# Start-up reordering: V projections of blocks 3 and 4 moved into the output bank, with matching changes to the PE, DVE, SP and Pool prologues

A Trainium2 kernel in raw Bass, reviewed for correctness before it was run.

## The reference

~~~python
import numpy as np
import jax
import jax.numpy as jnp
def _softmax(x, axis=-1):
    return jax.nn.softmax(x, axis=axis)
def _gelu(x):
    return jax.nn.gelu(x, approximate=True)
def _silu(x):
    return jax.nn.silu(x)
def _sigmoid(x):
    return jax.nn.sigmoid(x)
def _layernorm(x, axis=-1, eps=1e-05):
    m = jnp.mean(x, axis=axis, keepdims=True)
    v = jnp.var(x, axis=axis, keepdims=True)
    return (x - m) / jnp.sqrt(v + eps)
def _scatter_add(tgt, idx, src, axis=0):
    return tgt.at[idx].add(src)
def _segment_sum(src, seg, n):
    return jax.ops.segment_sum(src, seg, n)
kernel_name = 'mk_seq_postln_d1_jaxref_r4_80ed1f'
def setup_inputs(seed: int=0):
    np.random.seed(seed)
    _w = jnp.asarray
    def _L0_attn_setup():
        import jax, jax.numpy as jnp
        import numpy as np
        N_HEADS = 16
        WINDOW = 128
        EPS = 1e-06
        NEG_INF = -1e+30
        def _l2norm(t):
            n = jnp.sqrt(jnp.sum(t * t, axis=-1, keepdims=True))
            return t / jnp.maximum(n, EPS)
        key = jax.random.key(seed)
        ks = jax.random.split(key, 5)
        B, T, D = (2, 512, 256)
        scale = 1.0 / np.sqrt(D)
        return {'x': jax.random.normal(ks[0], (B, T, D), dtype=jnp.float32), 'Wq': jax.random.normal(ks[1], (D, D), dtype=jnp.float32) * scale, 'Wk': jax.random.normal(ks[2], (D, D), dtype=jnp.float32) * scale, 'Wv': jax.random.normal(ks[3], (D, D), dtype=jnp.float32) * scale, 'Wo': jax.random.normal(ks[4], (D, D), dtype=jnp.float32) * scale}
    _L0_attn_in = _L0_attn_setup()
    def _L0_ffn_setup():
        import jax, jax.numpy as jnp
        import numpy as np
        def _binarize(w):
            alpha = jax.lax.stop_gradient(jnp.mean(jnp.abs(w), axis=1, keepdims=True))
            bw = alpha * jnp.sign(w)
            return w + jax.lax.stop_gradient(bw - w)
        key = jax.random.key(seed)
        k1, k2, k3, k4, k5 = jax.random.split(key, 5)
        D, H = (256, 1024)
        x = jax.random.normal(k1, (64, 196, D), dtype=jnp.float32)
        w1 = jax.random.normal(k2, (H, D), dtype=jnp.float32) * 0.02
        b1 = jax.random.normal(k3, (H,), dtype=jnp.float32) * 0.02
        w2 = jax.random.normal(k4, (D, H), dtype=jnp.float32) * 0.02
        b2 = jax.random.normal(k5, (D,), dtype=jnp.float32) * 0.02
        return {'x': x, 'w1': w1, 'b1': b1, 'w2': w2, 'b2': b2}
    _L0_ffn_in = _L0_ffn_setup()
    _d = {'L0_attn_x': _L0_attn_in['x'], 'L0_attn_Wq': _L0_attn_in['Wq'], 'L0_attn_Wk': _L0_attn_in['Wk'], 'L0_attn_Wv': _L0_attn_in['Wv'], 'L0_attn_Wo': _L0_attn_in['Wo'], 'L0_ffn_w1': _L0_ffn_in['w1'], 'L0_ffn_b1': _L0_ffn_in['b1'], 'L0_ffn_w2': _L0_ffn_in['w2'], 'L0_ffn_b2': _L0_ffn_in['b2']}
    _x0 = _d['L0_attn_x']
    _d['L0_attn_x'] = jax.random.normal(jax.random.fold_in(jax.random.key(seed), 1), (1, 4096, 256), dtype=_x0.dtype)
    del _x0
    return _d
def reference(L0_attn_x, L0_attn_Wq, L0_attn_Wk, L0_attn_Wv, L0_attn_Wo, L0_ffn_w1, L0_ffn_b1, L0_ffn_w2, L0_ffn_b2):
    def _L0_attn_ref(x, Wq, Wk, Wv, Wo):
        import jax, jax.numpy as jnp
        import numpy as np
        N_HEADS = 16
        WINDOW = 128
        EPS = 1e-06
        NEG_INF = -1e+30
        def _l2norm(t):
            n = jnp.sqrt(jnp.sum(t * t, axis=-1, keepdims=True))
            return t / jnp.maximum(n, EPS)
        B, T, D = x.shape
        H, hd = (N_HEADS, D // N_HEADS)
        def proj(W):
            return jnp.einsum('btd,ed->bte', x, W).reshape(B, T, H, hd).transpose(0, 2, 1, 3)
        q = _l2norm(proj(Wq))
        k = _l2norm(proj(Wk))
        v = proj(Wv)
        attn = jnp.einsum('bhqd,bhkd->bhqk', q, k)
        pos = jnp.arange(T)
        rel = pos[None, :] - pos[:, None]
        mask = (rel < 0) | (rel >= WINDOW)
        base = jnp.linspace(0.0, 1.0, H, dtype=x.dtype)
        slopes = jnp.power(jnp.asarray(2.0, x.dtype), -(8.0 * base))
        alibi = -jnp.abs(rel).astype(x.dtype)[None, :, :] * slopes[:, None, None]
        bias = jnp.where(mask[None, :, :], jnp.asarray(NEG_INF, x.dtype), alibi)
        attn = jax.nn.softmax(attn + bias[None], axis=-1)
        out = jnp.einsum('bhqk,bhkd->bhqd', attn, v)
        out = out.transpose(0, 2, 1, 3).reshape(B, T, D)
        return jnp.einsum('btd,ed->bte', out, Wo)
    def _L0_ffn_ref(x, w1, b1, w2, b2):
        import jax, jax.numpy as jnp
        import numpy as np
        def _binarize(w):
            alpha = jax.lax.stop_gradient(jnp.mean(jnp.abs(w), axis=1, keepdims=True))
            bw = alpha * jnp.sign(w)
            return w + jax.lax.stop_gradient(bw - w)
        bw1 = _binarize(w1)
        h = jnp.einsum('bsd,hd->bsh', x, bw1) + b1
        h = jax.nn.gelu(h, approximate=False)
        bw2 = _binarize(w2)
        out = jnp.einsum('bsh,dh->bsd', h, bw2) + b2
        return out
    x = L0_attn_x
    x = _layernorm(x + _L0_attn_ref(x, L0_attn_Wq, L0_attn_Wk, L0_attn_Wv, L0_attn_Wo), axis=-1)
    x = _layernorm(x + _L0_ffn_ref(x, L0_ffn_w1, L0_ffn_b1, L0_ffn_w2, L0_ffn_b2), axis=-1)
    return x
_drawn_inputs = setup_inputs
def setup_inputs(seed=0):
    import zlib
    import numpy as np
    out = dict(_drawn_inputs(seed))
    spreads = {}
    factors = {'L0_ffn_b1': 8.0, 'L0_ffn_b2': 2.923}
    for name, (base, spread) in spreads.items():
        noise = np.random.default_rng([zlib.crc32(name.encode()), seed]).standard_normal(out[name].shape)
        drawn = base * np.exp(spread * noise) if base else spread * noise
        out[name] = jnp.asarray(drawn.astype(out[name].dtype))
    for name, factor in factors.items():
        out[name] = (out[name] * factor).astype(out[name].dtype)
    return out
~~~

## The kernel before

This version passed the check below.

Parts that the change does not touch are left out, as marked.

~~~python
import math
from contextlib import ExitStack
import numpy as np
import concourse.bass as bass
from concourse import mybir
F32 = mybir.dt.float32
F16 = mybir.dt.float16
I32 = mybir.dt.int32
ALU = mybir.AluOpType
ACT = mybir.ActivationFunctionType
AX = mybir.AxisListType
P = 128
D = 256
DC = D // P
T = 4096
NB = T // P
H = 16
HD = D // H
XS = 4
CH = 4
NC = H // CH
HID = 1024
HC = HID // P
GB = 4
NG = NB // GB
LATE = 7
Y_SCALE = 2.0 ** 11
NORM_EPS = 1e-6
LN_EPS = 1e-5
QK_SCALE = 2.0 ** 10
FADE_ZERO = 72
SLOPES = [2.0 ** (-8.0 * h / (H - 1)) for h in range(H)]
NORM_OPS = 6
WARM = 8
HEAD = 3
OWN_AT, NEAR_AT = (2, 3, 4, 5), (0, 1)
def head_of(c, hp, t):
    return CH * c + 2 * t + hp
SLOTS = [head_of(c, hp, t) for c in range(NC) for hp in range(2) for t in range(2)]
WO_SLOTS = [SLOTS[CH * (2 * half + k) + m] for k in range(DC) for m in range(CH) for half in range(2)]
def slope_parts(h):
    slope = float(np.float32(SLOPES[h]))
    unit = 2.0 ** (math.floor(math.log2(slope)) - 14)
    high = math.floor(slope / unit) * unit
    return high, slope - high
HIDDEN_BANKS = (2, 3, 4, 5, 6, 2, 3, 4, 7, 5, 6, 2, 3, 4, 7, 5)
FIRST_BANKS = (0, 2, 3, 4, 5, 6, 2, 3)
FIRST_BY_ACT = tuple(range(HC))
def hidden_bank(n, k, par):
    return FIRST_BANKS[k] if isinstance(n, int) and n == 0 else HIDDEN_BANKS[par * HC + k]
def high_count(n, k):
    if isinstance(n, int) and n == 0:
        return FIRST_BY_ACT.index(k) + 1
    return len(FIRST_BY_ACT) + n * HC - HC + k + 1
def bank_age(at):
    before = HIDDEN_BANKS + HIDDEN_BANKS[:at]
    return next(n for n in range(1, len(before) + 1) if before[-n] == HIDDEN_BANKS[at])
def count(sem_engine, sem, value):
    if isinstance(value, int) and value <= 0:
        return
    sem_engine.wait_ge(sem, value)
def norm_base(i, next3):
    return (i + 3) * NORM_OPS if next3 else NB * NORM_OPS + (i - NB + 3) * (NORM_OPS - 1) - 1
def norm_columns(next3, ln):
    return slice(0 if next3 else 2 * H, 2 * H + 1 if ln else 2 * H)
def build(nc, x, xT, wqkvT, woT, w1, w1T, b1c, w2T, b2, out):
    with ExitStack() as ctx:
        def sb(name, shape, dt=F32):
            return ctx.enter_context(nc.sbuf_tensor(name, shape, dt))
        def sem(name):
            return ctx.enter_context(nc.semaphore(name))
# ... lines 72 to 119 left out
               for at in (w12[:], prob[:, NEAR_AT[0]:NEAR_AT[1] + 1].rearrange("p s h q -> p s (h q)"))]
        bound = sb("bound", [P, HC])
        abs_bias = sb("abs_bias", [P, HC])
        bound1 = sb("bound1", [P, 1])
        bound_max = sb("bound_max", [1, 1])
        h_scale = sb("h_scale", [P, 1])
        h_unscale = sb("h_unscale", [P, 1])
        z = sb("z", [P, GB, D])
        resid_group = resid[:].rearrange("p (g b) d -> p g b d", b=GB)
        zstats = sb("zstats", [P, 6])
        last_stats = sb("last_stats", [P, 2, 6])
        zmv = sb("zmv", [P, 2, GB, 2])
        zrstd = sb("zrstd", [P, 2, GB])
        shift = sb("shift", [P, 2 * GB])
        fifth_shift = sb("fifth_shift", [P, 2])
        eps = sb("eps", [P, 1])
        ps = ctx.enter_context(nc.psum_tensor("ps", [P, 8, 512], F32))
        QK, VO, SC, OT = (0, 2), 1, 3, 7
        first_values = (ps[:, VO, 0:D], ps[:, OT, 0:D], ps[:, OT, D:2 * D])
        rden_in_psum = ps[:, VO, D + 192:D + 192 + H]
        late_rden = ps[:, VO, 0:H]
        parts_in_psum = tuple(ps[:, VO, D + 64 * n:D + 64 * n + 2 * H + 1] for n in range(3))
        def in_psum(i, next3):
            return next3 and (not isinstance(i, int) or i > -HEAD)
        def root_parts(i, next3):
            return parts_in_psum if in_psum(i, next3) else (half[:], nt_a[:], nt_b[:])
        ZBANKS, LAST_ZBANKS = (0, 1, 0, 1), (0, 1, 2, 3)
        LAST_HALVES = 3, 4
        turned_at, bound_at, mean_at = ps[0:1, VO, D:D + P], ps[:, VO, D + P:D + P + 1], ps[:, VO, 0:D]
        x_in = [sem(f"x_in_{n}") for n in range(XS)]
        wqk_in = [sem(f"wqk_in_{k}") for k in range(DC)]
        wv_in, wo_in = sem("wv_in"), sem("wo_in")
        first_resid = [sem("first_resid_pair"), sem("second_resid_pair")]
        w2_in, w1t_in, bias_in = sem("w2_in"), sem("w1t_in"), sem("bias_in")
        w1_in = sem("w1_in")
        consts = sem("consts")
        id_zero, idx_made, layout = sem("id_zero"), sem("idx_made"), sem("layout")
        id_made = sem("id_made")
        fade_made = sem("fade_made")
        qkproj_done, sq_done, ss_done, newton, qkn_done = (
            sem(n) for n in ("qkproj_done", "sq_done", "ss_done", "newton", "qkn_done"))
        first_high, first_low = sem("first_high"), sem("first_low")
        hi_done, lo_done, parts_ready = sem("hi_done"), sem("lo_done"), sem("parts_ready")
        qk_in = [sem("qk_in_even"), sem("qk_in_odd")]
        v_done, v_ready = sem("v_done"), sem("v_ready")
        s_done, exp_done, cut_ready = sem("s_done"), sem("exp_done"), sem("cut_ready")
        pv_done, sums_turned = sem("pv_done"), sem("sums_turned")
# ... lines 167 to 189 left out
        def _(sp):
            def load_block(n, slot):
                count(sp, v_done, n - XS + 1)
                sp.dma_start(xt[:, slot], xT[n]).then_inc(x_in[slot], 16)
                sp.dma_start(resid[:, n, :], x[n]).then_inc(x_in[slot], 16)
            def turn_parts(n, s):
                scored, doubled = (n - 2) * NC, n + 1
                if not isinstance(n, int):
                    scored, doubled = sp.to_reg(scored), sp.to_reg(doubled)
                sp.wait_ge(wv_in, 16)
                count(sp, s_done, scored)
                if isinstance(n, int) and n < HEAD:
                    sp.wait_ge(first_low, n + 1)
                sp.wait_ge(parts_ready, doubled)
                sp.dma_start_transpose(qkT[:, :, s, :],
                                       parts[:, s % 2].rearrange("p h a d -> p (h a d)")).then_inc(qk_in[s % 2], 16)
            sp.dma_start(wqkv[:, 0, 0:2 * D], wqkvT[:, 0, 0:2 * D]).then_inc(wqk_in[0], 16)
            for n in range(1, XS):
                sp.dma_start(xt[:, n], xT[n]).then_inc(x_in[n], 16)
            sp.dma_start(wqkv[:, :, 2 * D:3 * D], wqkvT[:, :, 2 * D:3 * D]).then_inc(wv_in, 16)
            sp.dma_start(w2_t, w2T).then_inc(w2_in, 16)
            for n in range(HEAD):
                load_block(XS + n, n)
                turn_parts(n, n)
            sp.dma_start(wo[:], woT).then_inc(wo_in, 16)
            turn_parts(3, 3)
            for n in range(2):
                sp.dma_start(resid[:, n, :], x[n]).then_inc(first_resid[0], 16)
            turn_parts(XS, 0)
            load_block(XS + 3, 3)
            for n in range(2, XS):
                sp.dma_start(resid[:, n, :], x[n]).then_inc(first_resid[1], 16)
            load_block(2 * XS, 0)
            for s in range(1, XS):
                turn_parts(XS + s, s)
                load_block(2 * XS + s, s)
            with sp.Fori(0, NB // XS - 5) as t:
                for s in range(XS):
                    turn_parts(t * XS + 2 * XS + s, s)
                    load_block(t * XS + 3 * XS + s, s)
            for dst, src in ((bias1, b1c), (bias2, b2)):
                sp.dma_start(dst[:], src).then_inc(bias_in, 16)
            for s in range(XS):
                cols = slice(s * HID // XS, s * HID // XS + HID // XS)
                turn_parts(NB - 3 * XS + s, s)
                load_block(NB - 2 * XS + s, s)
                sp.dma_start(w1_t[:, :, cols], w1T[:, :, cols]).then_inc(w1t_in, 16)
            for s in range(XS):
                rows = slice(s * HC // XS, s * HC // XS + HC // XS)
                turn_parts(NB - 2 * XS + s, s)
                load_block(NB - XS + s, s)
                sp.dma_start(w1_nat[:, rows, :], w1[:, rows, :]).then_inc(w1_in, 16)
            def turn_y(n, par):
                low, used = n * GB + GB, n * HC - HC
                if not isinstance(n, int):
                    low, used = sp.to_reg(low), sp.to_reg(used)
                sp.wait_ge(wv_in, 16)
# ... lines 247 to 277 left out
        def _(pe):
            def scores(i, c, par, slot, both):
                turned, taken = 8 * (i - par) + 16, i * NC + c - 1
                if not isinstance(i, int):
# ... lines 282 to 289 left out
                for t in range(2):
                    for hp in range(2):
                        row = slice(64 * hp, 64 * hp + 64)
                        queries = qkT[row, 2 * c + t]
                        for half, (first, last) in enumerate(windows):
# ... lines 295 to 300 left out
                            mm = nc.tensor.matmul(ps[keys, SC + 2 * (c % 2) + hp, 2 * P * t + first:2 * P * t + last],
                                                  qkT[row, H // 2 + 2 * c + t, slot, keys], moving,
                                                  start=True, stop=True)
                mm.then_inc(s_done, 1)
            def weighted_sum(q, c, slot, near=True, added_at=0):
                if c == 0:
                    pe.wait_ge(v_ready, q + 2 if near else NB)
                    count(pe, sums_turned, q)
                if c == added_at:
                    count(pe, resid_done, q - 1 if not isinstance(q, int) or q < NB - 2 else 0)
                if c % 2 == 0:
                    if near:
                        pe.wait_ge(cut_ready, (q + 1) * (NC // 2) + c // 2 + 1)
                    else:
                        pe.wait_ge(own_cut, c // 2 + 1)
                for n in range(2 if near else 1):
                    for m in range(CH):
                        if n == 0:
                            v, p = faded[:, 0, slot, CH * c + m, :], prob[:, OWN_AT[slot], CH * c + m, :]
                        else:
                            v, p = faded[:, 1, (slot + 1) % XS, CH * c + m, :], prob[:, NEAR_AT[(slot + 1) % 2], CH * c + m, :]
                        mm = nc.tensor.matmul(ps[32 * m:32 * m + HD + 1, OT, P * c:P * c + P], v, p,
                                              start=(n == 0), stop=(n == 1 or not near))
                if c == NC - 1:
                    mm.then_inc(pv_done, 1)
            def project_qk(n, slot):
                pe.wait_ge(x_in[slot], (n - slot) * (32 // XS) + 16)
                count(pe, qkn_done, n - 1)
                for k in range(DC):
                    mm = nc.tensor.matmul(ps[:, QK[slot % 2], :], xt[:, slot, k, :], wqkv[:, k, 0:2 * D],
                                          start=(k == 0), stop=(k == DC - 1))
                mm.then_inc(qkproj_done, 1)
            def first_value(n):
                pe.wait_ge(x_in[n], 16)
                for k in range(DC):
                    mm = nc.tensor.matmul(first_values[n], xt[:, n, k, :], wqkv[:, k, 2 * D:3 * D],
                                          start=(k == 0), stop=(k == DC - 1))
                mm.then_inc(v_done, 1)
            def project_v(n, slot, ahead=0):
                count(pe, v_ready, n)
                if not isinstance(n, int) or n < NB - 1:
                    pe.wait_ge(newton, norm_base(n - 2 + ahead, True) + NORM_OPS)
                count(pe, onorm_done, n - 3)
                for k in range(DC):
                    mm = nc.tensor.matmul(ps[:, VO, 0:D], xt[:, slot, k, :], wqkv[:, k, 2 * D:3 * D],
                                          start=(k == 0), stop=(k == DC - 1))
                mm.then_inc(v_done, 1)
            def project_out(q, par):
                pe.wait_ge(ot_ready, q + 1)
                pe.wait_ge(sums_turned, q + 2)
                for k in range(DC):
                    mm = nc.tensor.matmul(ps[:, OT, D * par:D * par + D], oT[:, par, k, :], wo[:, k, :],
                                          start=(k == 0), stop=(k == DC - 1))
                mm.then_inc(wo_done, 1)
            def project_late(q):
                pe.wait_ge(ot_ready, q + 1)
                pe.wait_ge(v_ready, NB)
                count(pe, resid_done, q if q > NB - 4 else 0)
                for k in range(DC):
                    mm = nc.tensor.matmul(ps[:, VO, D:2 * D], oT[:, q % 2, k, :], wo[:, k, :],
                                          start=(k == 0), stop=(k == DC - 1))
                mm.then_inc(wo_done, 1)
            def step(i, slot, out=True, pv=True, next1=True, next3=True, both=True, early=False,
                     amid=None, before_values=None, behind=None):
                par = slot % 2
                scores(i, 0, par, slot, both)
                scores(i, 1, par, slot, both)
                if amid:
                    amid()
# ... lines 370 to 383 left out
                if pv:
                    for c in range(NC):
                        weighted_sum(i - 2, c, (slot - 2) % XS)
            def keep_warm(times, bank):
                for n in range(times):
                    nc.tensor.matmul(ps[:, bank, 0:P], mean_ones[:], mean_ones[:], start=True, stop=True)
            pe.wait_ge(layout, 1)
            keep_warm(WARM, QK[1])
            for k in range(DC):
                pe.wait_ge(wqk_in[k], 16)
                pe.wait_ge(x_in[0], 16)
                mm = nc.tensor.matmul(ps[:, QK[0], :], xt[:, 0, k, :], wqkv[:, k, 0:2 * D], start=(k == 0), stop=(k == DC - 1))
            mm.then_inc(qkproj_done, 1)
            project_qk(1, 1)
            pe.wait_ge(wv_in, 16)
            first_value(0)
            project_qk(2, 2)
            pe.wait_ge(consts, 1)
            first_value(1)
            project_qk(3, 3)
            first_value(2)
            pe.wait_ge(consts, 2)
            for i in range(2):
                for c in (0, 1):
                    scores(i, c, i, i, i > 0)
                project_qk(i + 4, i)
                for c in (2, 3):
                    scores(i, c, i, i, i > 0)
            for c in (0, 1):
                scores(2, c, 0, 2, True)
            project_qk(6, 2)
            for c in (2, 3):
                scores(2, c, 0, 2, True)
            project_v(3, 3, ahead=1)
            for c in range(NC):
                weighted_sum(0, c, 0)
            for c in (0, 1):
                scores(3, c, 1, 3, True)
            project_v(4, 0, ahead=1)
            for c in (2, 3):
                scores(3, c, 1, 3, True)
            for c in range(NC):
                weighted_sum(1, c, 1)
            pe.wait_ge(wo_in, 16)
            with pe.Fori(0, (NB - 12) // XS) as t:
                for n in range(XS):
                    step(t * XS + 4 + n, n)
            def turn_bound():
                pe.wait_ge(bound_done, 1)
                pe.wait_ge(v_ready, NB)
                pe.wait_ge(onorm_done, NB - 3)
                nc.tensor.transpose(turned_at, bound1[:], id32[:]).then_inc(bound_turned, 1)
            def spread_bound():
                pe.wait_ge(bound_max_done, 1)
                nc.tensor.matmul(bound_at, mean_ones[0:1, :], bound_max[:], start=True, stop=True).then_inc(bound_all, 1)
            def hidden(n, k, par):
                bank = hidden_bank(n, k, par)
                if isinstance(n, int) and n == 0:
                    pe.wait_ge(sgn_ready, 3 + k // 2)
                    if k < 2:
                        pe.wait_ge(qkn_done, NB - 1 + k)
                    elif k < 6:
                        pe.wait_ge(exp_done, NB * NC - (k < 4))
                    else:
                        pe.wait_ge(hlo_done, FIRST_BANKS.index(bank) + 1)
                elif isinstance(n, int) and n == 1:
                    used = FIRST_BANKS + HIDDEN_BANKS[HC:HC + k]
                    if bank in used:
                        pe.wait_ge(hlo_done, max(at for at, b in enumerate(used) if b == bank) + 1)
                    else:
                        pe.wait_ge(sums_turned, NB)
                else:
                    pe.wait_ge(hlo_done, n * HC + k - bank_age(par * HC + k) + 1)
                if k == 0:
                    pe.wait_ge(y_in[par], (n - par) * 8 + 16)
                for m, (a, c) in enumerate((a, c) for a in range(2) for c in range(DC)):
                    mm = nc.tensor.matmul(ps[:, bank, :], sgn1[:, c, P * k:P * k + P], yT[:, par, a, c, :, :],
                                          start=(m == 0), stop=(m == 2 * DC - 1))
                mm.then_inc(h_done, 1)
            def means():
                pe.wait_ge(w2_summed, 4)
                pe.wait_ge(abs_done, 6)
                nc.tensor.matmul(mean_at, mean_ones[:], w2_sum[:], start=True, stop=True).then_inc(means_done, 1)
            def second(g, b, par, banks=ZBANKS):
                if b < 2 or banks is ZBANKS:
# ... lines 469 to 475 left out
                for m, (a, k) in enumerate((a, k) for a in range(2) for k in range(HC)):
# ... lines 477 to 480 left out
                    mm = nc.tensor.matmul(ps[:, banks[b], 0:D], hid[par][:, a, k, P * b:P * b + P], sgn2[:, k, :],
                                          start=(m == 0), stop=(m == 2 * HC - 1))
                mm.then_inc(ffn2_done, 1)
            def group_step(g, par):
                for b in range(GB):
# ... lines 486 to 545 left out
            for n in range(2):
                for m, (a, k) in enumerate((a, k) for a in range(2) for k in range(HC)):
                    mm = nc.tensor.matmul(ps[:, LAST_HALVES[n], 0:P], hid[1][:, a, k, P * (GB - 1):P * GB],
                                          sgn2[:, k, P * n:P * n + P], start=(m == 0), stop=(m == 2 * HC - 1))
                mm.then_inc(ffn2_done, 1)
        @block.scalar
        def _(act):
            def squares(n, par):
                act.wait_ge(qkproj_done, n + 1)
                count(act, ss_done, n)
                nc.scalar.activation(sq[:], ps[:, QK[par], :], ACT.Square, scale=1.0 / QK_SCALE).then_inc(sq_done, 1)
            def root(half_, ln_, y, done, base, seeded):
                act.wait_ge(done, base + seeded)
                nc.scalar.activation(ln_, half_, ACT.Ln, scale=-2.0).then_inc(done, 1)
                act.wait_ge(done, base + seeded + 1)
                nc.scalar.activation(y, ln_, ACT.Exp, scale=-0.5).then_inc(done, 1)
            def high_halves(n, par, first=False):
                act.wait_ge(qkn_done, n + 1)
                count(act, qk_in[par], 8 * (n - 2 - par) + 16 if not isinstance(n, int) or n >= 2 else 0)
# ... lines 565 to 578 left out
            def exps(i, c, slot, both=True):
                own, near = OWN_AT[slot], NEAR_AT[slot % 2]
                at = slice(near, own + 1, own - near)
                act.wait_ge(s_done, i * NC + c + 1)
                if c == 0:
                    count(act, pv_done, i - 2)
# ... lines 585 to 591 left out
                nc.scalar.activation(to, scored, ACT.Exp, scale=QK_SCALE ** -2).then_inc(exp_done, 1)
            def step(i, slot, next2=True, next3=True, ln=True, before_rows=None, amid=None, tail=None):
                par = slot % 2
                exps(i, 0, slot)
# ... lines 596 to 621 left out
            def signs1(quarter):
                cols = slice(quarter * HID // GB, quarter * HID // GB + HID // GB)
                act.wait_ge(w1t_in, 16 * XS)
                nc.scalar.activation(sgn1[:, :, cols], w1_t[:, :, cols], ACT.Sign).then_inc(sgn_ready, 1)
            act.dma_start(xt[:, 0], xT[0]).then_inc(x_in[0], 16)
            act.dma_start(wqkv[:, 1, 0:2 * D], wqkvT[:, 1, 0:2 * D]).then_inc(wqk_in[1], 16)
            nc.scalar.preload_act_table_set("natural_log_exp_and_others")
            act.wait_ge(layout, 4)
# ... lines 630 to 727 left out
        def _(dve):
# ... lines 729 to 738 left out
            def turn_sums(q):
                dve.wait_ge(pv_done, q + 1)
                count(dve, onorm_done, q)
                nc.vector.transpose(turned[:].rearrange("p b d -> p (b d)"), ps[:, OT, :]).then_inc(sums_turned, 1)
            def scale_sums(q, par):
                to = late_rden if isinstance(q, int) and q >= NB - 3 else rden_in_psum
                dve.wait_ge(sums_turned, q + 1)
                nc.vector.reciprocal(to, turned[:, :, HD]).then_inc(rden_done, 1)
                dve.wait_ge(rden_done, q + 1)
# ... lines 748 to 760 left out
            def add_output(q, par=0, late=False):
                if isinstance(q, int) and q == 0:
                    dve.wait_ge(first_resid[0], 16 * 2)
                dve.wait_ge(wo_done, q + 1)
                added = ps[:, VO, D:2 * D] if late else ps[:, OT, D * par:D * par + D]
                nc.vector.tensor_tensor(resid[:, q, :], resid[:, q, :], added, ALU.add).then_inc(resid_done, 1)
            def row_stats(n, to):
                dve.wait_ge(consts, 2)
                dve.wait_ge(resid_done, n + 1)
                count(dve, aggr_done, n)
                nc.vector.bn_stats(stats[:], resid[:, n, :]).then_inc(stats_done, 1)
                dve.wait_ge(consts, 2)
                dve.wait_ge(stats_done, n + 1)
                count(dve, y_done, n if to is mv else 0)
                nc.vector.bn_aggr(to[:], stats[:]).then_inc(aggr_done, 1)
            def double(n, par):
                dve.wait_ge(lo_done, n + 1)
                nc.vector.tensor_copy(parts[:, par, 0:H, 2:4, :],
                                      parts[:, par, 0:H, 0:2, :]).then_inc(parts_ready, 1)
            def split_keys(n):
                dve.wait_ge(hi_done, n + 1)
                par = n % 2
                nc.vector.tensor_tensor(parts[:, par, H:2 * H, 2:4, :],
                                        qkn[:, par, D:2 * D].rearrange("p (h d) -> p h d", d=HD).unsqueeze(2).to_broadcast(
                                            [P, H, 2, HD]),
                                        parts[:, par, H:2 * H, 0:2, :], ALU.subtract).then_inc(first_low, 1)
                double(n, par)
            def fade_values(n, slot):
                first = isinstance(n, int) and n < HEAD
                dve.wait_ge(v_done, HEAD if first else n + 1)
                count(dve, pv_done, n - 3)
                v = (first_values[n] if first else ps[:, VO, 0:D]).rearrange("p (h d) -> p h d", d=HD)
                nc.vector.tensor_tensor(faded[:, :, slot, :, 0:HD], v.unsqueeze(1).to_broadcast([P, 2, H, HD]),
                                        fade[:].unsqueeze(3).to_broadcast([P, 2, H, HD]), ALU.mult).then_inc(v_ready, 1)
            def sums_of(n):
                base = norm_base(n - 3, True)
                dve.wait_ge(sq_done, n + 1)
                count(dve, newton, base - NORM_OPS + 1)
                nc.vector.tensor_reduce(ss[:], sq[:].rearrange("p (h d) -> p h d", d=HD), AX.X, ALU.add).then_inc(ss_done, 1)
            def seeds_of(n, ln):
                to = root_parts(n - 3, True)[0]
                if ln:
                    dve.wait_ge(aggr_done, n - 6)
                    rsqrt_seed(mv[:, 1:2], to[:, 2 * H:2 * H + 1], LN_EPS, ALU.add, ln_seed, Y_SCALE)
                dve.wait_ge(ss_done, n + 1)
                count(dve, qkn_done, n)
                if ln:
                    dve.wait_ge(ln_seed, n - 6)
                rsqrt_seed(ss[:], to[:, 0:2 * H], (NORM_EPS / QK_SCALE) ** 2, ALU.max, newton)
            def round_of(i, next3, ln):
                cols = norm_columns(next3, ln)
                rsqrt_round(*(part[:, cols] for part in root_parts(i, next3)), rnorm[:, cols], newton, norm_base(i, next3))
            def normalise_rows(n, par):
                dve.wait_ge(newton, norm_base(n - 3, True) + NORM_OPS)
                count(dve, lo_done, n - 1)
                nc.vector.tensor_tensor(qkn[:, par, :].rearrange("p (h d) -> p h d", d=HD),
                                        ps[:, QK[par], :].rearrange("p (h d) -> p h d", d=HD),
                                        rnorm[:, 0:2 * H].unsqueeze(2).to_broadcast([P, 2 * H, HD]),
                                        ALU.mult).then_inc(qkn_done, 1)
            def y_row(n, next3):
                dve.wait_ge(consts, 2)
                dve.wait_ge(newton, norm_base(n + 4, next3) + NORM_OPS)
                nc.vector.tensor_scalar(resid[:, n, :], resid[:, n, :], mv[:, 0:1],
                                        rnorm[:, 2 * H:2 * H + 1], ALU.subtract, ALU.mult).then_inc(y_done, 1)
# ... lines 825 to 851 left out
            made.then_inc(layout, 1)
            nc.vector.memset(ps[:, OT, :], 0.0).then_inc(consts, 1)
            nc.vector.memset(ps[:, SC:SC + 4, :], 0.0)
            dve.wait_ge(idx_made, 1)
# ... lines 856 to 870 left out
            made.then_inc(consts, 1)
            def abs_w2(first, last):
                cols = slice(first, last)
                dve.wait_ge(w2_in, 16)
                nc.vector.tensor_reduce(w2_sum[:, cols], w2_t[:, :, cols].rearrange("p k d -> p d k"), AX.X, ALU.add,
                                        apply_absolute_value=True).then_inc(w2_summed, 1)
            def abs_w1(first, last):
                rows = slice(first, last)
                dve.wait_ge(w1_in, 16 * XS)
                nc.vector.tensor_reduce(alpha1[:, rows], w1_nat[:, rows, :], AX.X, ALU.add,
                                        apply_absolute_value=True).then_inc(abs_done, 1)
            def take_bound():
                dve.wait_ge(bound_turned, 1)
                nc.vector.tensor_reduce(bound_max[:], turned_at, AX.X, ALU.max).then_inc(bound_max_done, 1)
            sums_of(0)
            seeds_of(0, False)
            round_of(-3, True, False)
            normalise_rows(0, 0)
            sums_of(1)
            dve.wait_ge(v_done, 1)
            seeds_of(1, False)
            split_keys(0)
# ... lines 893 to 895 left out
            sums_of(2)
            seeds_of(2, False)
            split_keys(1)
            round_of(-1, True, False)
            normalise_rows(2, 0)
            dve.wait_ge(first_low, 2)
            sums_of(3)
            seeds_of(3, False)
            split_keys(2)
            round_of(0, True, False)
            normalise_rows(3, 1)
            dve.wait_ge(first_low, 3)
            fade_values(0, 0)
            sums_of(4)
            seeds_of(4, False)
            fade_values(1, 1)
            round_of(1, True, False)
            normalise_rows(4, 0)
            double(3, 1)
            fade_values(2, 2)
            sums_of(5)
            seeds_of(5, False)
            abs_w2(0, P // 2)
            round_of(2, True, False)
            normalise_rows(5, 1)
            double(4, 0)
            sums_of(6)
            abs_w2(P // 2, P)
            fade_values(3, 3)
            seeds_of(6, False)
            turn_sums(0)
            round_of(3, True, False)
            normalise_rows(6, 0)
            scale_sums(0, 0)
            double(5, 1)
            fade_values(4, 0)
            abs_w2(P, P + P // 2)
            step(4, 0, prev_ln=False, prev3=False)
            dve.wait_ge(first_resid[1], 16 * 2)
            with dve.Fori(0, (NB - 12) // XS) as t:
                for n in range(XS):
                    step(t * XS + 5 + n, (n + 1) % XS)
            def size_of_bias():
                dve.wait_ge(bias_in, 16 * 2)
                nc.vector.scalar_tensor_tensor(out=abs_bias[:], in0=bias1[:], scalar=-1.0, in1=bias1[:], op0=ALU.mult,
                                               op1=ALU.max).then_inc(abs_done, 1)
            def bound_rows():
                dve.wait_ge(abs_done, 3)
                nc.vector.tensor_tensor(bound[:], abs_bias[:], alpha1[:], ALU.add).then_inc(abs_done, 1)
                dve.wait_ge(abs_done, 4)
                nc.vector.tensor_reduce(bound1[:], bound[:], AX.X, ALU.max).then_inc(bound_done, 1)
                nc.vector.tensor_scalar(alpha1[:], alpha1[:], 1.0 / (D * Y_SCALE), None, ALU.mult).then_inc(abs_done, 1)
            def scale_bound():
                dve.wait_ge(bound_all, 1)
                nc.vector.tensor_scalar(bound1[:], bound_at, 1e-30 / HID, HID * 2.0 ** -14, ALU.max, ALU.mult).then_inc(abs_done, 1)
            def hidden_scales():
                dve.wait_ge(abs_done, 6)
# ... lines 953 to 968 left out
            turn_sums(NB - 6)
            dve.wait_ge(newton, norm_base(NB - 4, True) + 3)
            scale_sums(NB - 6, 0)
            round_of(NB - 4, True, True)
# ... lines 973 to 1001 left out
            def scale_out(g, b, banks=ZBANKS):
                m = g * GB + b
                dve.wait_ge(ffn2_done, m + 1)
                if not isinstance(g, int) or g > 0:
                    dve.wait_ge(zsum, m - GB + 1)
                nc.vector.tensor_tensor(z[:, b, :], ps[:, banks[b], 0:D], alpha2[:], ALU.mult).then_inc(zscaled, 1)
            def statistics(g, b, par, stat=None):
                m = g * GB + b
# ... lines 1010 to 1132 left out
        def _(pool):
# ... lines 1134 to 1150 left out
            def cut_pair(i, pair, slot, both=True):
                own = cut_tile(i, pair, slot, 0)
                if both:
                    cut_tile(i, pair, slot, 1).then_inc(cut_ready, 1)
                else:
                    own.then_inc(cut_ready, 1)
            def low_halves(n, par):
                split = pool.to_reg(n + 1)
                pool.wait_ge(id_zero, 2)
                pool.wait_ge(hi_done, split)
                src = qkn[:, par, :].rearrange("p (h d) -> p h d", d=HD)
                nc.gpsimd.tensor_tensor(parts[:, par, 0:H, 1, :], src[:, 0:H, :], parts[:, par, 0:H, 0, :],
                                        ALU.subtract)
                nc.gpsimd.tensor_tensor(parts[:, par, H:2 * H, 2:4, :],
                                        src[:, H:2 * H, :].unsqueeze(2).to_broadcast([P, H, 2, HD]),
                                        parts[:, par, H:2 * H, 0:2, :], ALU.subtract).then_inc(lo_done, 1)
            def step(i, slot, next2=True, both=True, low_at=1, ahead=0, behind=None):
                for pair in range(NC // 2):
                    if next2 and pair == low_at:
                        low_halves(i + 2 + ahead, (slot + ahead) % 2)
                    cut_pair(i, pair, slot, both)
                if behind:
                    behind()
            for n in range(HEAD):
                pool.wait_ge(first_high, n + 1)
                nc.gpsimd.tensor_tensor(parts[:, n % 2, 0:H, 1, :], qkn[:, n % 2, 0:D].rearrange("p (h d) -> p h d", d=HD),
                                        parts[:, n % 2, 0:H, 0, :], ALU.subtract).then_inc(lo_done, 1)
            step(0, 0, both=False, ahead=1)
            step(1, 1, ahead=1)
            step(2, 2, ahead=1)
            step(3, 3, next2=False)
            step(4, 0, low_at=0)
            with pool.Fori(0, (NB - 12) // XS) as t:
                for n in range(XS):
                    step(t * XS + 5 + n, (n + 1) % XS, low_at=0)
            def low_y(n, b, par):
                m = n * GB + b
                blocks = m + 1
                pool.wait_ge(id_zero, 2)
                pool.wait_ge(yhi_done, blocks)
                nc.gpsimd.tensor_tensor(yparts[:, par, 1, :, b, :], resid4[:, m, :, :], yparts[:, par, 0, :, b, :],
                                        ALU.subtract).then_inc(ylo_done, 1)
            def add_b2(n, b):
                m = n * GB + b
                blocks = m + 1
                pool.wait_ge(id_zero, 2)
                pool.wait_ge(ylo_done, blocks)
                nc.gpsimd.tensor_tensor(resid[:, m, :], resid[:, m, :], bias2[:], ALU.add).then_inc(yb_done, 1)
# ... lines 1199 to 1266 left out
_OUT = "out_dram"
def kernel(L0_attn_x, L0_attn_Wq, L0_attn_Wk, L0_attn_Wv, L0_attn_Wo, L0_ffn_w1, L0_ffn_b1, L0_ffn_w2, L0_ffn_b2):
# ... lines 1269 to 1288 left out
    args = [nc.dram_tensor(f"in_{n}", a.shape, F32, kind="ExternalInput").ap() for n, a in arrays.items()]
    out = nc.dram_tensor(_OUT, (T, D), F32, kind="ExternalOutput").ap()
# ... lines 1291 to 1294 left out
~~~

## The change

The prologue should stop waiting for the V/root bank `VO` while the first blocks fill the pipeline. Blocks 3 and 4 now project V into the two halves of bank `OT`, as blocks 1 and 2 already did, so they no longer wait for the Newton rounds that live in `VO`. The Q/K projections of blocks 5 and 6, the load of block 7, the first output scaling and the Pool low-half split of block 5 are moved to suit. The steady-state loops are meant to stay as they were.

~~~diff
--- before.py
+++ after.py
@@ -32,8 +32,9 @@
 SLOPES = [2.0 ** (-8.0 * h / (H - 1)) for h in range(H)]
 NORM_OPS = 6
 WARM = 8
 HEAD = 3
+EARLY = 5
 OWN_AT, NEAR_AT = (2, 3, 4, 5), (0, 1)
 def head_of(c, hp, t):
     return CH * c + 2 * t + hp
 SLOTS = [head_of(c, hp, t) for c in range(NC) for hp in range(2) for t in range(2)]
@@ -134,9 +135,9 @@
         fifth_shift = sb("fifth_shift", [P, 2])
         eps = sb("eps", [P, 1])
         ps = ctx.enter_context(nc.psum_tensor("ps", [P, 8, 512], F32))
         QK, VO, SC, OT = (0, 2), 1, 3, 7
-        first_values = (ps[:, VO, 0:D], ps[:, OT, 0:D], ps[:, OT, D:2 * D])
+        first_values = (ps[:, VO, 0:D],) + tuple(ps[:, OT, D * half:D * half + D] for half in (0, 1, 0, 1))
         rden_in_psum = ps[:, VO, D + 192:D + 192 + H]
         late_rden = ps[:, VO, 0:H]
         parts_in_psum = tuple(ps[:, VO, D + 64 * n:D + 64 * n + 2 * H + 1] for n in range(3))
         def in_psum(i, next3):
@@ -212,12 +213,12 @@
                 load_block(XS + n, n)
                 turn_parts(n, n)
             sp.dma_start(wo[:], woT).then_inc(wo_in, 16)
             turn_parts(3, 3)
+            load_block(XS + 3, 3)
             for n in range(2):
                 sp.dma_start(resid[:, n, :], x[n]).then_inc(first_resid[0], 16)
             turn_parts(XS, 0)
-            load_block(XS + 3, 3)
             for n in range(2, XS):
                 sp.dma_start(resid[:, n, :], x[n]).then_inc(first_resid[1], 16)
             load_block(2 * XS, 0)
             for s in range(1, XS):
@@ -330,17 +331,18 @@
                     mm = nc.tensor.matmul(ps[:, QK[slot % 2], :], xt[:, slot, k, :], wqkv[:, k, 0:2 * D],
                                           start=(k == 0), stop=(k == DC - 1))
                 mm.then_inc(qkproj_done, 1)
             def first_value(n):
-                pe.wait_ge(x_in[n], 16)
+                count(pe, v_ready, n if n >= HEAD else 0)
+                pe.wait_ge(x_in[n % XS], (n - n % XS) * (32 // XS) + 16)
                 for k in range(DC):
-                    mm = nc.tensor.matmul(first_values[n], xt[:, n, k, :], wqkv[:, k, 2 * D:3 * D],
+                    mm = nc.tensor.matmul(first_values[n], xt[:, n % XS, k, :], wqkv[:, k, 2 * D:3 * D],
                                           start=(k == 0), stop=(k == DC - 1))
                 mm.then_inc(v_done, 1)
-            def project_v(n, slot, ahead=0):
+            def project_v(n, slot):
                 count(pe, v_ready, n)
                 if not isinstance(n, int) or n < NB - 1:
-                    pe.wait_ge(newton, norm_base(n - 2 + ahead, True) + NORM_OPS)
+                    pe.wait_ge(newton, norm_base(n - 2, True) + NORM_OPS)
                 count(pe, onorm_done, n - 3)
                 for k in range(DC):
                     mm = nc.tensor.matmul(ps[:, VO, 0:D], xt[:, slot, k, :], wqkv[:, k, 2 * D:3 * D],
                                           start=(k == 0), stop=(k == DC - 1))
@@ -405,24 +407,26 @@
             pe.wait_ge(consts, 2)
             for i in range(2):
                 for c in (0, 1):
                     scores(i, c, i, i, i > 0)
-                project_qk(i + 4, i)
+                if i == 0:
+                    project_qk(4, 0)
                 for c in (2, 3):
                     scores(i, c, i, i, i > 0)
-            for c in (0, 1):
+                project_qk(i + 5, i + 1)
+            first_value(3)
+            for c in range(NC):
                 scores(2, c, 0, 2, True)
-            project_qk(6, 2)
-            for c in (2, 3):
-                scores(2, c, 0, 2, True)
-            project_v(3, 3, ahead=1)
+            pe.wait_ge(v_ready, 4)
             for c in range(NC):
                 weighted_sum(0, c, 0)
             for c in (0, 1):
                 scores(3, c, 1, 3, True)
-            project_v(4, 0, ahead=1)
+            pe.wait_ge(sums_turned, 1)
+            first_value(4)
             for c in (2, 3):
                 scores(3, c, 1, 3, True)
+            pe.wait_ge(v_ready, 5)
             for c in range(NC):
                 weighted_sum(1, c, 1)
             pe.wait_ge(wo_in, 16)
             with pe.Fori(0, (NB - 12) // XS) as t:
@@ -785,10 +789,10 @@
                                             [P, H, 2, HD]),
                                         parts[:, par, H:2 * H, 0:2, :], ALU.subtract).then_inc(first_low, 1)
                 double(n, par)
             def fade_values(n, slot):
-                first = isinstance(n, int) and n < HEAD
-                dve.wait_ge(v_done, HEAD if first else n + 1)
+                first = isinstance(n, int) and n < EARLY
+                dve.wait_ge(v_done, max(HEAD, n + 1) if first else n + 1)
                 count(dve, pv_done, n - 3)
                 v = (first_values[n] if first else ps[:, VO, 0:D]).rearrange("p (h d) -> p h d", d=HD)
                 nc.vector.tensor_tensor(faded[:, :, slot, :, 0:HD], v.unsqueeze(1).to_broadcast([P, 2, H, HD]),
                                         fade[:].unsqueeze(3).to_broadcast([P, 2, H, HD]), ALU.mult).then_inc(v_ready, 1)
@@ -915,21 +919,22 @@
             fade_values(2, 2)
             sums_of(5)
             seeds_of(5, False)
             abs_w2(0, P // 2)
+            fade_values(3, 3)
             round_of(2, True, False)
             normalise_rows(5, 1)
             double(4, 0)
             sums_of(6)
+            seeds_of(6, False)
             abs_w2(P // 2, P)
-            fade_values(3, 3)
-            seeds_of(6, False)
             turn_sums(0)
+            dve.wait_ge(newton, norm_base(3, True) + 3)
+            scale_sums(0, 0)
             round_of(3, True, False)
             normalise_rows(6, 0)
-            scale_sums(0, 0)
+            fade_values(4, 0)
             double(5, 1)
-            fade_values(4, 0)
             abs_w2(P, P + P // 2)
             step(4, 0, prev_ln=False, prev3=False)
             dve.wait_ge(first_resid[1], 16 * 2)
             with dve.Fori(0, (NB - 12) // XS) as t:
@@ -1168,17 +1173,19 @@
                 for pair in range(NC // 2):
                     if next2 and pair == low_at:
                         low_halves(i + 2 + ahead, (slot + ahead) % 2)
                     cut_pair(i, pair, slot, both)
+                if next2 and low_at == NC // 2:
+                    low_halves(i + 2 + ahead, (slot + ahead) % 2)
                 if behind:
                     behind()
             for n in range(HEAD):
                 pool.wait_ge(first_high, n + 1)
                 nc.gpsimd.tensor_tensor(parts[:, n % 2, 0:H, 1, :], qkn[:, n % 2, 0:D].rearrange("p (h d) -> p h d", d=HD),
                                         parts[:, n % 2, 0:H, 0, :], ALU.subtract).then_inc(lo_done, 1)
             step(0, 0, both=False, ahead=1)
             step(1, 1, ahead=1)
-            step(2, 2, ahead=1)
+            step(2, 2, low_at=2, ahead=1)
             step(3, 3, next2=False)
             step(4, 0, low_at=0)
             with pool.Fori(0, (NB - 12) // XS) as t:
                 for n in range(XS):
~~~

## The check

The check is the build for the chip, then a run in the instruction-level simulator with its race detector on. The run must end, and the outputs must be finite and agree with the reference within bounds. The ways it can end:

A. it passes
B. a data race: two accesses to the same memory (SBUF, PSUM or DRAM) that nothing orders, a PSUM bank conflict among them
C. a semaphore race: a wait that different increments can meet, or an increment or clear that is not ordered with a wait and can change what the wait sees
D. deadlock or hang: instructions wait on each other for ever, whether the build finds the cycle, the simulator stops, or the run times out
E. NaN or inf turns up in an output or on the way
F. wrong values: finite, but they differ from the reference by more than the check allows
G. a read of memory that was never written or still holds another tile's data, or an access out of bounds
H. the build refuses the kernel: no space, an operand or instruction that the hardware rules do not allow, or a check of the builder such as low-precision accumulation
I. the chip stops the program with an error

## The review, before the run

**Bank OT (7), the place that changed most.**
- `first_value(3)` writes `OT[0:D]`, which held block 1. `count(pe, v_ready, n if n >= HEAD else 0)` waits for `v_ready >= 3`, so DVE has finished reading both halves.
- `fade_values(3)` waits for `v_done >= max(3, 4) = 4`. The new `pe.wait_ge(v_ready, 4)` then stands before `weighted_sum(0)`, whose own wait is only `v_ready >= 2`. Without the new line the sums would overwrite V3.
- `first_value(4)` writes `OT[D:2D]` after `sums_turned >= 1` and `v_ready >= 4`, so `turn_sums(0)` has read the bank. `fade_values(4)` waits for `v_done >= 5`, and `pe.wait_ge(v_ready, 5)` precedes `weighted_sum(1)`.
- No two engines touch bank 7 unordered. Old V values left in rows 17..31 of each quadrant are finite. They land in `turned` columns past `HD`, as V1 and V2 did before.
- Each group starts with `start=True`, so the accumulate bits are renewed.

**Bank VO (1).**
- PE no longer writes it between `first_value(0)` and `project_v(5)`. That call waits for `newton >= norm_base(3)+6 = 42`, `onorm_done >= 2` and `v_ready >= 5`, the same values as before with the default `ahead=0`.
- `scale_sums(0)` now writes `rden_in_psum` before `round_of(3)`, while ACT's Ln for block 6 uses the same bank. `dve.wait_ge(newton, norm_base(3, True) + 3)` waits for 39: seed, Ln and Exp. ACT is therefore out of the bank. The tail uses the same pattern at `NB - 4`.
- `fade_values(3)` sits between `seeds_of(5)` and `round_of(2)` but reads bank 7, so it does not meet ACT in bank 1.

**Loads.**
- `load_block(7, 3)` waits for `v_done >= 4`, so `first_value(3)` and `project_qk(3)` have read `xt[:, 3]`.
- `first_value(3)` waits for `x_in[3] >= 16`, and no later increment can come before it. `first_value(4)` waits for `x_in[0] >= 4*8+16 = 48`, which is all three DMAs. `load_block(8, 0)` waits for `v_done >= 5`.

**Q/K banks.** `project_qk(5)` needs `qkn_done >= 4` and `project_qk(6)` needs `qkn_done >= 5`. Both still guard reuse of banks 2 and 0.

**Deadlock, the least certain area because ACT's start-up order is not shown.**
- DVE at `fade_values(3)` waits for `first_value(3)`. That sits behind `scores(1, 3)` (`exp_done >= 6`) and `project_qk(6)` (`normalise_rows(4)`, already issued).
- This closes a cycle if ACT runs `high_halves(5)`, which needs `normalise_rows(5)`, before `exps(1, 1)`. Pool pairs block 5 with step 2, so ACT very likely does too.
- `project_qk(5)` now precedes `scores(1, 0)`, so `root(0)` must come before `exps(1, 0)` on ACT. The normal order of blocks gives that.
- `turn_sums(0)` needs `weighted_sum(0)`: `v_ready >= 4` and `cut_ready` up to 4. Neither depends on later DVE work. `seeds_of(6)` comes before it, so `root(3)` can run.
- `fade_values(4)` before `double(5)` is safe: `first_value(4)` needs `scores(3, 0..1)`, fed by `turn_parts(3)` and `exps(2, *)`, not by `double(5)`.
- On SP, `load_block(7, 3)` now blocks ahead of `turn_parts(4)`. Nothing before `first_value(3)` needs that transpose.
- Pool with `low_at=2` still runs `low_halves(5)` exactly once, after the loop over pairs. `lo_done >= 6` is needed first by `double(5)` and block 7.

**Counts and build.** `v_done` and `v_ready` each still reach 5 before the steady steps. `faded` slot 0 is guarded by `pv_done >= 1`. The visible calls with `ahead=` on `project_v` are gone. Block 5 in `step(4)` is not below `EARLY`, so it reads `VO`. The arithmetic is unchanged.

Chances: A 86%, B 4%, C 1%, D 6%, E 0.5%, F 1%, G 0.5%, H 0.5%, I 0.5%.

Forecast: A.

## The result

The version passed the check. It also gave the right result on a Trainium2 chip.

## An earlier try

An earlier version of this change failed with a data race:

~~~text
PsumBankConflict: PSUM bank conflict (core 0): DVE WRITE(ps) and the earlier Activation READ(ps) both use PSUM bank 1, partitions 0-31, and nothing orders them: the earlier instruction is Activation instruction #49 and engine DVE is only synchronized with Activation instructions through #44. Two engines may not access one 2048-byte PSUM bank within the same 32-partition quadrant at the same time, reads included and whether or not their bytes overlap (here partitions 0-127 on Activation and 0-127 on DVE): the bank is one single-ported RAM per partition and the hardware does not arbitrate. On trn2 the NEFF runs to completion and NRT reports TRAINIUM_NC_ERROR_TYPE_PSUM_COLLISION (NRT_EXEC_COMPLETED_WITH_ERR, code 1004), a colliding read can return corrupted data and a colliding Activation or DVE write is mostly dropped; measured for every pairing of a PE write, an Activation read or write and a DVE read or write in one block, clean across quadrants and across banks. Order the two with a semaphore wait, or put them on different banks. (neuron-cc's scheduler fences such pairs, in a pass concourse does not run; Tile serializes the accesses to each PSUM bank.)
[cut]
~~~

From that version to this one:

~~~diff
--- before.py
+++ after.py
@@ -922,18 +922,19 @@
             abs_w2(0, P // 2)
             fade_values(3, 3)
             round_of(2, True, False)
             normalise_rows(5, 1)
             double(4, 0)
             sums_of(6)
             seeds_of(6, False)
             abs_w2(P // 2, P)
             turn_sums(0)
+            dve.wait_ge(newton, norm_base(3, True) + 3)
             scale_sums(0, 0)
             round_of(3, True, False)
             normalise_rows(6, 0)
             fade_values(4, 0)
             double(5, 1)
             abs_w2(P, P + P // 2)
             step(4, 0, prev_ln=False, prev3=False)
             dve.wait_ge(first_resid[1], 16 * 2)
             with dve.Fori(0, (NB - 12) // XS) as t:
~~~

## Which parts matter

Each of these was run through the same check:

- the change without its part at lines 334 to 417 (from `pe.wait_ge(x_in[n], 16)`) of the kernel before: was refused by the build ("IndexError: list index out of range /   line 1297, in kernel: build(nc, *args, out.rearrange("(g b p) d -> g p b d", b=GB, p=P)) /   line 278, in build: @block.tensor")
- the change without its part at lines 919 to 931 (from `round_of(2, True, False)`) of the kernel before: passed the check

## Why

**The bank 1 order on DVE decided the outcome.** `scale_sums(0, 0)` writes `rden_in_psum`, which lies in bank `VO` (1). Block 6's root parts lie in the same bank, because `in_psum(3, True)` holds, and ACT's `root` runs Ln on the first of them. `seeds_of(6, False)` hands those parts to ACT before `scale_sums(0, 0)` in DVE's code.

- In the old order `round_of(3, True, False)` stood between the two. The change moves `scale_sums(0, 0)` ahead of that round, so the order has to come from somewhere else.
- It comes from `dve.wait_ge(newton, norm_base(3, True) + 3)`, which is 36 + 3 = 39. That fits one increment each for the seed, Ln and Exp. The body of `rsqrt_seed` is left out, so the single seed increment is inferred.
- The same guard stands before `scale_sums(NB - 6, 0)` in the tail.

Two runs isolate this line, and a third undoes the DVE part at lines 919 to 931. The earlier try differs only by that wait and failed with a PSUM bank conflict: DVE's write to `ps` against an Activation read in bank 1. With the wait the version passed. With the DVE part at lines 919 to 931 undone it also passed. The wait is therefore needed because of the move, and the DVE order before the change was also safe with the new PE code.

**Bank 7 (`OT`) now holds V3 and V4.**
- `first_value(3)` reuses `OT[0:D]` after `v_ready >= 3`, so DVE has read V0 to V2.
- `pe.wait_ge(v_ready, 4)` keeps `weighted_sum(0)` off the bank until DVE has read V3. That call's own `v_ready` wait is only for `q + 2` = 2.
- `pe.wait_ge(sums_turned, 1)` keeps `first_value(4)` from overwriting sums that `turn_sums(0)` has still to read.
- `pe.wait_ge(v_ready, 5)` then guards `weighted_sum(1)`, whose own `v_ready` wait is for 3.
- Dropping one of these could leave PE and DVE unordered in bank 7, unless a wait in the parts left out covers it (not run).

**Loads.** `x_in[0]` reaches 48 from block 0 (16) and the two DMAs of `load_block(4, 0)` (32). `first_value(4)` waits for (4 - 0) * 8 + 16 = 48. `load_block(8, 0)` cannot add to it before `v_done >= 5`, which is `first_value(4)` itself. The old body waited on `x_in[n]`, a list of four. With the part at lines 334 to 417 undone, the later call `first_value(4)` remains and meets that old body, which explains the IndexError. That run shows that the parts belong together and says nothing about ordering.

**Liveness.**
- In DVE's code `normalise_rows(4, 0)` precedes `fade_values(3, 3)`. In PE's code `project_qk(6, 2)` precedes `first_value(3)`. The projection waits for `qkn_done >= 5`, which DVE has already given when it waits for `v_done >= 4`.
- In SP's code `load_block(7, 3)` now precedes `turn_parts(4, 0)` and waits for `v_done >= 4`. The scores that precede `first_value(3)` read the transposes of blocks 0 and 1, and `turn_parts(0)` to `turn_parts(3)` stand earlier.
- In DVE's code `turn_sums(0)` precedes `fade_values(4, 0)`. In PE's code `weighted_sum(0)` precedes `first_value(4)`. DVE and PE thus meet these waits in the same order.

**Pool.** With `low_at=2` the test `pair == low_at` is never true in a loop over two pairs. The new `if next2 and low_at == NC // 2` runs `low_halves(5)` once instead. `lo_done` counts 3 from the `HEAD` loop and then 4, 5 and 6 from steps 0, 1 and 2, which is what `double(5, 1)` waits for. Without the new branch block 5's low halves would not be made and every later `lo_done` count would be one short: `double(5, 1)` would wait for ever or be released by `low_halves(6)` in step 4 (not run).

**Not settled.** ACT's start-up order is left out, so its share of the deadlock argument rests on the passing run. None of the bank 7 waits was removed alone.

## On a chip

A simulator pass leaves open what earlier kernels left in PSUM's data and written-bits, and real engine timing, in which a bank collision can end with status 1004; both points rest on the Trainium skill's page "PSUM — Partial Sum Buffer". Here the version was also run on a Trainium2 chip and gave the right result, so for correctness that gap is closed for the run shown; nothing shown gives its speed.

## The review in hindsight

The forecast was right. The step that decided it is under bank VO: "`dve.wait_ge(newton, norm_base(3, True) + 3)` waits for 39: seed, Ln and Exp. ACT is therefore out of the bank." The earlier try, which lacked exactly this line, failed with a conflict in bank 1, so the review checked the place that had broken in that try. Matching it with the guard at `NB - 4` was a sound check, since the seed's increments are not printed.

The bank 7 chain was also traced correctly, including that the `v_ready` wait inside `weighted_sum(0)` is only for 2. The largest remaining doubt was deadlock, tied to ACT's unseen order. That was a fair place for it, and the run ended. No real flaw stands out.

## What to carry to other kernels

When an instruction moves ahead of one that waits, list what that wait was ordering for it, and for PSUM that another engine also uses, bank by bank and not address by address. Here moving `scale_sums` before `round_of` lost an order against ACT in a shared PSUM bank, and one explicit wait restored it. The Trainium skill's page "PSUM — Partial Sum Buffer" says that disjoint columns of one bank still collide within a 32-partition quadrant, so a scratch area beside another engine's operands needs a semaphore. When a helper is called with a larger index, also check every list that it indexes, as the IndexError over `first_value(4)` shows.
